# A change to a kernel

A Trainium2 kernel in raw Bass. Each change is traced through the code before it is run; then its result is given, and at the end why.

## The inputs

The reference program's inputs, by name, type and shape:

~~~text
x: float32 [8, 512, 256]
ctx_1024: float32 [8, 512, 256]
mask_BxS2_bf1: bool [8, 512]
L0_attn_W_q: float32 [256, 256]
L0_attn_W_k: float32 [256, 256]
L0_attn_W_v: float32 [256, 256]
L0_attn_W_g: float32 [256, 256]
L0_attn_W_o: float32 [256, 256]
L0_attn_log_decay: float32 [256]
L0_xattn_Wq: float32 [256, 1024]
L0_xattn_bq: float32 [1024]
L0_xattn_Wk: float32 [256, 1024]
L0_xattn_bk: float32 [1024]
L0_xattn_Wv: float32 [256, 1024]
L0_xattn_bv: float32 [1024]
L0_xattn_Wo: float32 [1024, 256]
L0_xattn_bo: float32 [256]
L0_ffn_fast_b: float32 [16, 16]
L0_ffn_w_fc: float32 [1024, 256]
L0_ffn_w_proj: float32 [256, 1024]
L0_ffn_u: float32 [1024, 16]
L0_ffn_v: float32 [16, 256]
L0_ffn_gate: float32 []
~~~

## The kernel

This version passes the check below. Parts that the changes do not touch are left out, as marked.

~~~python
from contextlib import ExitStack
import concourse.bass as bass
from concourse import mybir
ACT = mybir.ActivationFunctionType
ALU = mybir.AluOpType
AX = mybir.AxisListType
F32 = mybir.dt.float32
F32R = mybir.dt.float32r
F16 = mybir.dt.float16
BF16 = mybir.dt.bfloat16
U8 = mybir.dt.uint8
P = 128
B, T, D = 8, 512, 256
DK = D // P
NT = T // P
# ... lines 16 to 18 left out
PAIRS = HEADS // 2
HALF = PAIRS // 2
# ... lines 21 to 47 left out
def decoder_layer(nc, a, out):
    x1_dram = nc.dram_tensor("x1_scratch", [D, B * T], F32, kind="Internal").ap()
    y2_dram = nc.dram_tensor("y2_scratch", [D, B * T], F32, kind="Internal").ap()
    with ExitStack() as whole:
        def sb(ctx, name, shape, dt):
            return ctx.enter_context(nc.sbuf_tensor(name, shape, dt))
        def sem(name):
            return whole.enter_context(nc.semaphore(name))
# ... lines 56 to 66 left out
        ps = whole.enter_context(nc.psum_tensor("ps", [P, 8, T], F32))
# ... lines 68 to 70 left out
        with ExitStack() as attention:
# ... lines 72 to 78 left out
            with ExitStack() as ctx:
                ca = cross_attention_phase(block, ctx, sb, sem, a, c, ps, x1_dram, y2_dram, la, f)
        ffn_phase(block, f, ca, c, sem, y2_dram, out)
class Tail:
    pass
class FeedForward:
    RH = 4
    def __init__(self, ctx, sb, named_sem, c, ps):
        def sem(name):
            return named_sem("c_" + name)
# ... lines 89 to 91 left out
        self.y3, self.sq3 = (sb(ctx, n, [P, DK, T], F32) for n in ("y3", "sq3"))
        self.est2, self.inv2, self.rs2, self.y3_sum = (sb(ctx, n, [P, T], F32) for n in ("est2", "inv2", "rs2", "y3_sum"))
        self.tern = sb(ctx, "tern_r", [P, HK, D], F32R)
        y2_odd, x2_odd = (sb(ctx, n, [P, DK, T], F32) for n in ("y2_odd", "x2_odd"))
        self.w_hi = sb(ctx, "wfc_hi", [P, DK, HID], F32R)
        self.w_lo = sb(ctx, "wfc_lo", [P, DK, HID], F32R)
        y2_even, x2_even = (sb(ctx, n, [P, DK, T], F32) for n in ("y2_even", "x2_even"))
        self.y2, self.x2 = (y2_even, y2_odd), (x2_even, x2_odd)
        with ExitStack() as first:
            self.first_sum, self.first_rs = (sb(first, n, [P, T], F32) for n in ("first_sum", "first_rs"))
            self.first_sq = sb(first, "first_sq", [P, DK, T], F32)
        self.first_est, self.first_inv = self.first_sq[:, 0], self.first_sq[:, 1]
        self.x_hi, self.x_lo = zip(*((sb(ctx, "cx_hi" + n, [P, DK, T], F32R), sb(ctx, "cx_lo" + n, [P, DK, T], F32R))
# ... lines 105 to 115 stand in the diff
        self.sq2_out, self.sq2_sum_out, self.var2_ps, self.est2_out, self.rs2_out, self.x2_out, self.x_split = sems(
            "sq2_out", "sq2_sum_out", "var2_ps", "est2_out", "rs2_out", "x2_out", "x_split")
        self.h_ps, self.relu_out, self.hi_out, self.rr_out, self.lo_out, self.p_ps, self.y3_out = sems(
            "h_ps", "relu_out", "hi_out", "rr_out", "lo_out", "p_ps", "y3_out")
        self.HIDDEN = [ps[:, i, :] for i in (3, 6, 1, 2)]
        self.STAT2_FIRST, self.STAT2, self.STAT3 = ps[:, 3, :], ps[:, 0, :], ps[:, 5, :]
        self.OUT = (ps[:, 4, :], ps[:, 7, :])
    def stat2(self, b):
        return self.STAT2_FIRST if isinstance(b, int) and b == 0 else self.STAT2
    def squares2(self, b):
        return (self.first_sq, self.first_sum) if isinstance(b, int) and b == 0 else (self.sq2, self.sq2_sum)
    def norm2(self, b):
# ... lines 128 to 135 left out
    def weights_lo(self, dve, k):
        dve.wait_ge(self.w_round, k + 1)
        dve.tensor_tensor(self.w_lo[:, k], self.c["wfc"][:, k], f32(self.w_hi[:, k]), ALU.subtract).then_inc(
            self.w_split, 1)
    def ternary(self, pool):
        pool.tensor_copy(self.tern[:], self.c["tern"][:]).then_inc(self.tern_out, 1)
# ... lines 142 to 161 left out
    def sum_squares2(self, dve, b, first):
# ... lines 163 to 165 left out
        sq, total = self.squares2(b)
        dve.tensor_tensor(total[:], sq[:, 0], sq[:, 1], ALU.add).then_inc(self.sq2_sum_out, 1)
# ... lines 168 to 171 left out
    def inverse_root(self, dve, stat, norm, est_out, rs_out, b):
        est, inv, rs = norm
        dve.wait_ge(est_out, 3 * b + 3)
        dve.scalar_tensor_tensor(out=rs, in0=stat, scalar=self.c["eps"][:, 0:1], in1=inv, op0=ALU.add,
                                 op1=ALU.mult).then_inc(rs_out, 1)
        dve.wait_ge(rs_out, 2 * b + 1)
        dve.scalar_tensor_tensor(out=rs, in0=rs, scalar=-3.0, in1=est, op0=ALU.add,
# ... lines 179 to 192 left out
    def split2_lo(self, dve, b, par):
        dve.wait_ge(self.x_split, 2 * b + 1)
        dve.tensor_tensor(self.x_lo[par][:], self.x2[par][:], f32(self.x_hi[par][:]), ALU.subtract).then_inc(
            self.x_split, 1)
def linear_attention_phase(block, ctx, sb, named_sem, a, c, ps, x1_dram):
    def sem(name):
        return named_sem("a_" + name)
# ... lines 200 to 256 left out
    est_out, rs_out, x1_out, stored = sem("est_out"), sem("rs_out"), sem("x1_out"), sem("stored")
# ... lines 258 to 264 left out
    def _(sp):
# ... lines 266 to 287 left out
        def load_and_store(b, par):
            sp.wait_ge(y_out, 2 * b - 2)
            sp.dma_start(x[:, par], batch_cols(a["xT"], b)).then_inc(x_in[par], 16)
            if b >= 3:
                sp.wait_ge(x1_out, b - 2)
                sp.dma_start(batch_cols(x1_dram, b - 3), x1[:]).then_inc(stored, 16)
# ... lines 294 to 297 left out
        sp.wait_ge(stored, 16)
        sp.dma_start(c["raw"][:, 0], batch_cols(x1_dram, 0)).then_inc(raw_in, 16)
        sp.wait_ge(x1_out, B - 2)
        sp.dma_start(batch_cols(x1_dram, B - 3), x1[:]).then_inc(stored, 16)
        def store_x1(b):
            sp.wait_ge(x1_out, b + 1)
            sp.dma_start(batch_cols(x1_dram, b), x1[:]).then_inc(stored, 16)
        la.store_x1 = store_x1
    @block.gpsimd
    def _(pool):
        pool.wait_ge(x_in[1], 16)
        for i, w in enumerate(("wq", "wk", "wv")):
# ... lines 310 to 313 left out
            for j in range(CHUNKS):
# ... lines 315 to 317 left out
                pool.tensor_tensor(c[w + "_lo"][part], stage[part], f32(c[w + "_hi"][part]),
                                   ALU.subtract).then_inc(stage_split, 1)
        for k in range(DK):
# ... lines 321 to 323 left out
            pool.tensor_tensor(wfc[:, k], above[:, k], wfc[:, k], ALU.subtract).then_inc(f_step, 1)
# ... lines 325 to 327 left out
            pool.tensor_tensor(c["wfc"][:, k], c["wfc"][:, k], wfc[:, k], ALU.add).then_inc(f_step, 1)
        for k in range(DK):
# ... lines 330 to 332 left out
            pool.tensor_tensor(c["tern"][:, rows], c["tern"][:, rows], wpr[:, rows], ALU.subtract).then_inc(f_step, 1)
# ... lines 334 to 392 left out
    def _(dve):
# ... lines 394 to 396 left out
        def split_x(b, par):
# ... lines 398 to 402 left out
            dve.tensor_tensor(x_lo[:, par], x[:, par], f32(x_hi[:, par]), ALU.subtract).then_inc(x_split, 1)
        def split_weight(i, w, src):
            dve.tensor_copy(w_hi[w][:], src).then_inc(w_split, 1)
            dve.wait_ge(w_split, 2 * i + 1)
            dve.tensor_tensor(w_lo[w][:], src, f32(w_hi[w][:]), ALU.subtract).then_inc(w_split, 1)
# ... lines 408 to 418 left out
        for j in range(5):
            dve.tensor_scalar(nbit[:], bits[:, j, :], -1.0, 1.0, ALU.mult, ALU.add).then_inc(pow_step, 1)
            n += 1
            dve.wait_ge(pow_step, n)
            dve.scalar_tensor_tensor(out=factor[:], in0=bits[:, j, :], scalar=decay[:, j:j + 1],
                                     in1=nbit[:], op0=ALU.mult, op1=ALU.add).then_inc(pow_step, 1)
# ... lines 425 to 432 left out
        def finish_y(b, par):
            for m in range(DK):
# ... lines 435 to 437 left out
                dve.scalar_tensor_tensor(out=y[:, m], in0=x[:, par, m], scalar=2.0, in1=VY[:, m],
                                         op0=ALU.mult, op1=ALU.add).then_inc(y_out, 1)
# ... lines 440 to 442 left out
            dve.tensor_tensor(tile_sum[:], y[:, 0], y[:, 1], ALU.add).then_inc(y_sum_out, 1)
        def sum_squares(b):
            dve.wait_ge(sq_out, b + 1)
            dve.wait_ge(mean_ps, b + 1)
            dve.tensor_tensor(tile_sum[:], sq[:, 0], sq[:, 1], ALU.add).then_inc(sq_sum_out, 1)
        def subtract_mean(b):
# ... lines 449 to 453 left out
            dve.tensor_tensor(dev[:], y[:], mean, ALU.subtract).then_inc(dev_out, 1)
# ... lines 455 to 461 left out
        def root(b):
# ... lines 463 to 465 left out
            dve.scalar_tensor_tensor(out=rs[:], in0=ST, scalar=c["eps"][:, 0:1], in1=inv[:], op0=ALU.add,
                                     op1=ALU.mult).then_inc(rs_out, 1)
            dve.wait_ge(rs_out, 2 * b + 1)
            dve.scalar_tensor_tensor(out=rs[:], in0=rs[:], scalar=-3.0, in1=est[:], op0=ALU.add,
                                     op1=ALU.mult).then_inc(rs_out, 1)
        def scale_x1(b):
            dve.wait_ge(rs_out, 2 * b + 2)
            if not (isinstance(b, int) and b == 0):
                dve.wait_ge(stored, 16 * b)
# ... lines 475 to 481 left out
        def split_gated(b):
# ... lines 483 to 487 left out
            dve.tensor_tensor(og_lo[:], og[:], f32(og_hi[:]), ALU.subtract).then_inc(og_split, 1)
# ... lines 489 to 536 left out
        def sum_out_weights():
            dve.wait_ge(f_abs, 2)
            dve.tensor_reduce(psc[:], wabs[:].rearrange("p k (j n) -> p n (k j)", n=D), AX.X,
                              ALU.add).then_inc(f_sum, 1)
# ... lines 541 to 545 left out
        dve.tensor_tensor(scale[:], wabs[:, 0], wabs[:, 1], ALU.add).then_inc(f_sum, 1)
# ... lines 547 to 555 left out
    def _(pe):
# ... lines 557 to 562 left out
        def project(bank, w, r_hi, r_lo, m):
            return split_matmul(pe, bank, [(w_hi[w][:, k, m * P:(m + 1) * P], w_lo[w][:, k, m * P:(m + 1) * P],
                                            r_hi[:, k], r_lo[:, k]) for k in range(DK)])
        def queries(b, par):
            if not (isinstance(b, int) and b == 0):
                pe.wait_ge(gate_used, b)
            for m in range(DK):
                project(QO[:, m], "M", x_hi[:, par], x_lo[:, par], m).then_inc(qm_ps, 1)
        def outputs(b):
            pe.wait_ge(og_split, 2 * b + 2)
            pe.wait_ge(v_out, 2 * b + 2)
            for m in range(DK):
                project(VY[:, m], "WoT", og_hi, og_lo, m).then_inc(y_ps, 1)
        def gates(b, par):
# ... lines 577 to 579 left out
            for m in range(DK):
                mm = project(G[:, m], "WgT", x_hi[:, par], x_lo[:, par], m)
# ... lines 582 to 683 left out
    la.raw_in, la.vec_in, la.f_step, la.stored, la.stage_split = raw_in, vec_in, f_step, stored, stage_split
    la.qm_ps, la.g_out, la.s_out, la.gate_used, la.y_out, la.rs_out = qm_ps, g_out, s_out, gate_used, y_out, rs_out
    return la
def cross_attention_phase(block, ctx, sb, named_sem, a, c, ps, x1_dram, y2_dram, la, f):
    def sem(name):
        return named_sem("b_" + name)
    ca = Tail()
# ... lines 691 to 693 left out
    att_hi, att_lo = (sb(ctx, "att_" + n, [P, HALF, T], F32R) for n in ("hi", "lo"))
# ... lines 695 to 698 left out
    acc, acc_lo = sb(ctx, "acc", [P, 2, T], F32), sb(ctx, "acc_lo", [P, 2, T], F16)
    acc_hi = sb(ctx, "acc_hi", [P, 2, T], F16)
    prob = sb(ctx, "prob", [P, NT, 2, T], F32)
# ... lines 702 to 709 left out
    mcol = sb(ctx, "mcol", [P, NT], F32)
    sb(ctx, "spare_end", [P, NT, P - 4], F32)
    nmx = sb(ctx, "nmx", [P, 2, NT, 2], F32R)
    ones_r = sb(ctx, "ones_r", [P, P], F32R)
    ones_h = sb(ctx, "ones_h", [P, DH], F16)
    wo = c["wo"]
    wo_sum, wo_mean = (sb(ctx, n, [P, PAIRS], F32) for n in ("wo_sum", "wo_mean"))
    bo = sb(ctx, "bo_centred", [P, DK], F32)
    x_in, ctx_in, mask_in, mcol_in, res_in = (sem(n) for n in ("x_in", "ctx_in", "mask_in", "mcol_in", "res_in"))
    consts, mask_done, mcol_out = sem("consts"), sem("mask_done"), sem("mcol_out")
    x_rounded, x_split, c_rounded, c_split = sem("x_rounded"), sem("x_split"), sem("c_rounded"), sem("c_split")
    q_ps, q_hi_out, q_lo_out = sem("q_ps"), sem("q_hi_out"), sem("q_lo_out")
    k_ps, k_hi_out, k_lo_out = sem("k_ps"), sem("k_hi_out"), sem("k_lo_out")
    smax_ps, nm_out, row_in = sem("smax_ps"), sem("nm_out"), [sem("row_in_even"), sem("row_in_odd")]
    st_ps, exp_out, pv_ps, pvc_out, acc_out = sem("st_ps"), sem("exp_out"), sem("pv_ps"), sem("pvc_out"), sem("acc_out")
    sum_hi_out, sum_lo_out = sem("sum_hi_out"), sem("sum_lo_out")
    den_ps, log_out, recip0_out = sem("den_ps"), sem("log_out"), sem("recip0_out")
    wo_split = sem("wo_split")
    wo_summed, wo_centred, bo_ps, bo_centred = sem("wo_summed"), sem("wo_centred"), sem("bo_ps"), sem("bo_centred")
    newton, norm_out, att_hi_out, att_out = sem("newton"), sem("norm_out"), sem("att_hi_out"), sem("att_out")
    v_ps, v_out, o_ps, o_out, stored = sem("v_ps"), sem("v_out"), sem("o_ps"), sem("o_out"), sem("stored")
    OWN = (slice(0, DH), slice(DH, P))
    SCORE = (ps[:, 0:2, :], ps[:, 2:4, :])
    SMAX = (ps[:, 4:6, :], ps[:, 6:8, :])
    FIRST_KEY, FIRST_QUERY = (ps[:, 2, :], ps[:, 3, :]), (ps[:, 6, :], ps[:, 0, :])
    FIRST_SMAX = (FIRST_KEY, FIRST_QUERY)
# ... lines 736 to 742 stand in the diff
    def _(sp):
        def load_masks(b):
            sp.dma_start(mask_u8[:], row_of(a["mask"], b).partition_broadcast(P)).then_inc(mask_in, 16)
            cols = a["mask_cols"][b] if isinstance(b, int) else \
                a["mask_cols"][bass.ds(b, 1)].rearrange("b p k -> (b p) k")
            sp.dma_start(mcol_u8[:], cols).then_inc(mcol_in, 16)
        def load_context(b):
            sp.wait_ge(c_split, b)
            sp.dma_start(raw_c, batch_cols(a["cT"], b)).then_inc(ctx_in, 16)
        def load_inputs(b):
            sp.wait_ge(x_split, b)
            sp.dma_start(raw_x, batch_cols(x1_dram, b)).then_inc(x_in, 16)
# ... lines 755 to 758 left out
        def store(b):
            sp.wait_ge(o_out, 4 * b + 4)
            sp.dma_start(batch_cols(y2_dram, b), y2[:]).then_inc(stored, 16)
        def load_residual(b):
            if not (isinstance(b, int) and b == 0):
                sp.wait_ge(stored, 16 * b)
            sp.dma_start(y2[:], batch_cols(x1_dram, b)).then_inc(res_in, 16)
        def load_norm(b):
            sp.wait_ge(stored, 16 * b + 16)
# ... lines 768 to 802 left out
        sp.wait_ge(la.stored, 16 * B)
# ... lines 804 to 809 left out
    def _(pool):
        def add_key_tiles(g, kt, first):
            total = acc[:]
            pool.wait_ge(exp_out, 4 * g + kt + 1)
            if kt == 1:
                if not first:
                    pool.wait_ge(sum_lo_out, g)
                pool.tensor_tensor(total, prob[:, 0], prob[:, 1], ALU.add).then_inc(acc_out, 1)
            else:
                pool.wait_ge(acc_out, 3 * g + kt - 1)
                pool.tensor_tensor(total, total, prob[:, kt], ALU.add).then_inc(acc_out, 1)
        EDGE = 16
        flat, flat_hi = (t[:].rearrange("p h t -> p (h t)") for t in (acc, acc_hi))
        def high_sums(g, first):
            pool.wait_ge(acc_out, 3 * g + 3)
            if not first:
                pool.wait_ge(den_ps, g)
            pool.tensor_tensor(flat_hi[:, :EDGE], flat[:, :EDGE], c["ones_w"][:, :EDGE], ALU.mult).then_inc(sum_hi_out, 1)
            pool.tensor_copy(flat_hi[:, EDGE:], flat[:, EDGE:]).then_inc(sum_hi_out, 1)
        def low_sums(g):
            pool.wait_ge(sum_hi_out, 2 * g + 2)
            pool.tensor_tensor(acc_lo[:], acc[:], acc_hi[:], ALU.subtract).then_inc(sum_lo_out, 1)
        def split_x(b):
            pool.wait_ge(x_rounded, b + 1)
            pool.tensor_tensor(x_lo[:], raw_x, f32(x_hi[:]), ALU.subtract).then_inc(x_split, 1)
        def split_c(b):
            pool.wait_ge(c_rounded, b + 1)
            pool.tensor_tensor(c_lo[:], raw_c, f32(c_hi[:]), ALU.subtract).then_inc(c_split, 1)
        def centre_output_weight(half):
            rows = slice(half * HALF, half * HALF + HALF)
            means = wo_mean[:, rows].rearrange("p (k o) -> p k o", o=1).to_broadcast([P, HALF, D])
            pool.wait_ge(wo_summed, 2)
            pool.tensor_tensor(wo[:, rows], wo[:, rows], means, ALU.subtract).then_inc(wo_centred, 1)
        def split_output_weight(half):
            rows = slice(half * HALF, half * HALF + HALF)
            pool.wait_ge(wo_centred, half + 1)
            pool.tensor_copy(wo_hi[:, rows], wo[:, rows]).then_inc(wo_split, 1)
            pool.wait_ge(wo_split, 2 * half + 1)
            pool.tensor_tensor(wo_lo[:, rows], wo[:, rows], f32(wo_hi[:, rows]), ALU.subtract).then_inc(wo_split, 1)
# ... lines 849 to 854 stand in the diff
                add_key_tiles(g, 2, False)
                add_key_tiles(g, 3, False)
                high_sums(g, first and p == 0)
                low_sums(g)
                if first and p == HALF:
                    centre_output_weight(1)
# ... lines 861 to 869 stand in the diff
        pool.tensor_copy(c_hi[:], raw_c).then_inc(c_rounded, 1)
        split_c(0)
        pool.tensor_copy(x_hi[:], raw_x).then_inc(x_rounded, 1)
        split_x(0)
        pool.wait_ge(la.gate_used, B)
        pool.memset(f32(shift[:]), 0.0).then_inc(consts, 1)
        centre_output_weight(0)
        pool.wait_ge(la.y_out, 2 * B)
        split_output_weight(0)
        batch(0, True, False)
        with pool.Fori(1, B - 1) as b:
# ... lines 881 to 883 left out
    def _(act):
        def exps(b, g, i, first):
# ... lines 886 to 888 left out
            if not first:
                if i == 0:
                    act.wait_ge(pv_ps, g)
                act.wait_ge(acc_out, 3 * g - 3 + max(i, 1))
            act.activation(prob[:, i].rearrange("p h t -> p (h t)"), SCORE[i % 2].rearrange("p h t -> p (h t)"),
                           ACT.Exp, scale=SCALE, bias=mcol[:, i:i + 1]).then_inc(exp_out, 1)
        def values_copied(g, par, first):
# ... lines 896 to 898 left out
            act.activation(pvc[:, par], PV, ACT.Copy).then_inc(pvc_out, 1)
        def reciprocal_estimate(g, first):
            act.wait_ge(den_ps, g + 1)
            if not first:
                act.wait_ge(newton, 2 * g)
            act.activation(recip0[:], DEN, ACT.Ln).then_inc(log_out, 1)
            act.wait_ge(log_out, g + 1)
            act.activation(recip0[:], recip0[:], ACT.Exp, scale=-1.0).then_inc(recip0_out, 1)
        def attended_hi(b, g, p, first):
            act.wait_ge(norm_out, g + 1)
            if p == HALF:
# ... lines 910 to 912 left out
            act.activation(att_hi[:, p % HALF], DEN, ACT.Identity, bias=c["bv"][:, p:p + 1]).then_inc(att_hi_out, 1)
# ... lines 914 to 916 left out
        def queries_hi(g, p, bank=QUERY):
            act.wait_ge(q_ps, g + 1)
            act.activation(q_hi[:, p % 2], bank, ACT.Identity, bias=c["bq"][:, p:p + 1]).then_inc(q_hi_out, 1)
        def values_out(b, tiles, banks=VAL):
            for i in tiles:
                kt, n = divmod(i, 2)
                act.wait_ge(v_ps, 8 * b + i + 1)
                act.activation(v[:, kt, n * T:(n + 1) * T], banks[i % 2], ACT.Copy).then_inc(v_out, 1)
        def round_x(b):
            act.wait_ge(x_in, 16 * b)
            act.wait_ge(q_ps, PAIRS * b)
# ... lines 928 to 932 left out
        def batch(b, first, last):
            for p in range(PAIRS):
# ... lines 935 to 946 left out
                if first and p == 1:
                    act.wait_ge(la.stored, 16 * B)
                if p > 0:
                    attended_hi(b, g - 1, p - 1, first)
                elif not first:
                    attended_hi(b - 1, g - 1, PAIRS - 1, False)
# ... lines 953 to 960 left out
                if last and p == HALF:
# ... lines 962 to 981 left out
        def last_reciprocal():
            reciprocal_estimate(PAIRS * B - 1, False)
        def last_attended():
            attended_hi(B - 1, PAIRS * B - 1, PAIRS - 1, False)
        ca.last_reciprocal_estimate, ca.last_attended_hi = last_reciprocal, last_attended
    @block.vector
    def _(dve):
        tiles_scored = dve.alloc_register("tiles_scored")
        def prepare_mask(b, first):
# ... lines 991 to 993 left out
            dve.tensor_scalar(mask[:], mask_u8[:], 1.0, -MASKED, ALU.subtract, ALU.mult).then_inc(mask_done, 1)
        def prepare_mask_columns(b, first):
            dve.wait_ge(mcol_in, 16 * b + 16)
            if not first:
                dve.wait_ge(exp_out, 4 * PAIRS * b)
            dve.tensor_scalar(mcol[:], mcol_u8[:], 1.0, -MASKED, ALU.subtract, ALU.mult).then_inc(mcol_out, 1)
        def negated_maxima(b, g, p):
            if p == 0:
                dve.wait_ge(mask_done, b + 1)
            for t in range(NT):
# ... lines 1004 to 1008 left out
                for h in range(2):
                    dve.tensor_tensor_reduce(junk[:, t % 2, h], SMAX[t % 2][:, h], mask[:], -1.0, -LOWEST, ALU.add,
                                             ALU.min, nmx[:, p % 2, t, h:h + 1]).then_inc(nm_out, 1)
        def first_maxima(t):
            dve.wait_ge(smax_ps, t + 1)
            for h in range(2):
                dve.tensor_tensor_reduce(junk[:, t % 2, h], FIRST_SMAX[t % 2][h], mask[:], -1.0, -LOWEST, ALU.add,
                                         ALU.min, nmx[:, 0, t, h:h + 1]).then_inc(nm_out, 1)
        def reciprocal(g):
            dve.wait_ge(recip0_out, g + 1)
            dve.tensor_tensor(DEN, DEN, recip0[:], ALU.mult).then_inc(newton, 1)
            dve.wait_ge(newton, 2 * g + 1)
            dve.scalar_tensor_tensor(out=DEN, in0=DEN, scalar=2.0, in1=recip0[:], op0=ALU.subtract,
                                     op1=ALU.mult).then_inc(newton, 1)
        def normalise(g, p):
            dve.wait_ge(newton, 2 * g + 2)
            dve.wait_ge(pvc_out, g + 1)
            dve.scalar_tensor_tensor(out=DEN, in0=pvc[:, p % 2], scalar=-1.0, in1=DEN, op0=ALU.mult,
                                     op1=ALU.mult).then_inc(norm_out, 1)
        def attended_lo(g, p):
            dve.wait_ge(att_hi_out, g + 1)
            dve.scalar_tensor_tensor(out=att_lo[:, p % HALF], in0=DEN, scalar=c["bv"][:, p:p + 1],
                                     in1=f32(att_hi[:, p % HALF]), op0=ALU.add, op1=ALU.subtract).then_inc(att_out, 1)
        def keys_lo(g, p, bank=KEY):
            dve.wait_ge(k_hi_out, g + 1)
            dve.scalar_tensor_tensor(out=k_lo[:, p % 2], in0=bank, scalar=c["bk"][:, p:p + 1],
                                     in1=f32(k_hi[:, p % 2]), op0=ALU.add, op1=ALU.subtract).then_inc(k_lo_out, 1)
        def queries_lo(g, p, bank=QUERY):
            dve.wait_ge(q_hi_out, g + 1)
            dve.scalar_tensor_tensor(out=q_lo[:, p % 2], in0=bank, scalar=c["bq"][:, p:p + 1],
                                     in1=f32(q_hi[:, p % 2]), op0=ALU.add, op1=ALU.subtract).then_inc(q_lo_out, 1)
        def projected_out(b, half, tiles=range(DK), banks=OUT):
            for m in tiles:
                if m == 0 and half == 0:
                    dve.wait_ge(res_in, 16 * b + 16)
                if m == 0 and half == 1:
                    dve.wait_ge(o_out, 2 * DK * b + DK)
                dve.wait_ge(o_ps, DK * (2 * b + half) + m + 1)
                if half == 0:
                    dve.scalar_tensor_tensor(out=y2[:, m], in0=banks[m], scalar=bo[:, m:m + 1],
# ... lines 1049 to 1054 stand in the diff
                nxt = not (last and p == PAIRS - 1)
                nxt2 = not (last and p >= PAIRS - 2)
                p2 = (p + 2) % PAIRS
                pn, bn = (p + 1, b) if p < PAIRS - 1 else (0, b + 1)
                if nxt:
                    negated_maxima(bn, g + 1, pn)
                if p == PAIRS - 2 and not last:
                    prepare_mask(b + 1, False)
                if p == PAIRS - 1 and not last:
# ... lines 1064 to 1073 stand in the diff
                if last and p == 0:
                    f.weights_lo(dve, 0)
                    f.weights_lo(dve, 1)
                    f.sum_squares2(dve, 0, True)
                if p == 0 and not first:
                    projected_out(b - 1, 1)
                if last and p == HALF:
                    f.root2(dve, 0)
                    projected_out(b, 0, (0,))
                    f.scale2(dve, 0, 0)
                    projected_out(b, 0, (1,))
                    f.split2_hi(dve, 0, 0)
                elif p == HALF:
# ... lines 1087 to 1098 left out
        dve.tensor_tensor(bo[:], c["bo"][:], ps[:, 1, 0:1].to_broadcast([P, DK]), ALU.subtract).then_inc(bo_centred, 1)
# ... lines 1100 to 1105 left out
        dve.tensor_reduce(wo_sum[:], wo[:], AX.X, ALU.add).then_inc(wo_summed, 1)
# ... lines 1107 to 1118 left out
        def last_reciprocal():
            reciprocal(PAIRS * B - 1)
            normalise(PAIRS * B - 1, PAIRS - 1)
        ca.last_reciprocal = last_reciprocal
        ca.last_attended_lo = lambda: attended_lo(PAIRS * B - 1, PAIRS - 1)
        ca.last_projected = lambda m: projected_out(B - 1, 1, (m,), LAST_OUT)
    @block.tensor
    def _(pe):
# ... lines 1127 to 1134 left out
        def queries(b, g, p, bank=QUERY):
            if p == 0:
                pe.wait_ge(x_split, b + 1)
            heads(bank, "wq", x_hi, x_lo, p).then_inc(q_ps, 1)
        def key_scores(g, p, kt):
            par, cols, banks = p % 2, slice(kt * P, (kt + 1) * P), SCORE[kt % 2]
            if kt == 0:
# ... lines 1142 to 1146 left out
            if kt == 0:
# ... lines 1148 to 1156 left out
        def max_scores(g, p, t):
            par, toks = p % 2, slice(t * P, (t + 1) * P)
            for h in range(2):
                mm = pe.matmul(SMAX[t % 2][:, h], q_hi[OWN[h], par, toks], k_hi[OWN[h], par], start=True, stop=True)
            mm.then_inc(smax_ps, 1)
        def weighted_values(g, p, tiles):
            for kt in tiles:
                if kt == 0:
                    pe.wait_ge(exp_out, 4 * g + 3)
                for h in range(2):
                    cols = slice((2 * p + h) * DH, (2 * p + h + 1) * DH)
                    mm = pe.matmul(PV[OWN[h], :], v[:, kt, cols], prob[:, kt, h, :],
                                   start=(kt == 0), stop=(kt == NT - 1))
            if tiles[-1] == NT - 1:
                mm.then_inc(pv_ps, 1)
        def sums(g):
            for n, part in enumerate((acc_hi, acc_lo)):
                pe.wait_ge((sum_hi_out, sum_lo_out)[n], (2 * g + 2, g + 1)[n])
                for h in range(2):
                    mm = pe.matmul(DEN[OWN[h], :], ones_h[:], part[:, h, :], start=(n == 0), stop=(n == 1))
            mm.then_inc(den_ps, 1)
        def values(b, tiles, banks=VAL):
            for i in tiles:
                kt, n = divmod(i, 2)
                if i >= 2:
                    pe.wait_ge(v_out, 8 * b + i - 1)
                split_matmul(pe, banks[i % 2], [
                    (c_hi[:, k, kt * P:(kt + 1) * P], c_lo[:, k, kt * P:(kt + 1) * P],
                     c["wv_hi"][:, k, n * T:(n + 1) * T], c["wv_lo"][:, k, n * T:(n + 1) * T])
                    for k in range(DK)]).then_inc(v_ps, 1)
        def project(b, half, first, banks=OUT):
            if first:
                pe.wait_ge(wo_split, 2 * half + 2)
            pe.wait_ge(att_out, PAIRS * b + HALF * half + HALF - 1)
            for m in range(DK):
                cols = slice(m * P, (m + 1) * P)
                for i in range(HALF):
                    p = HALF * half + i
                    if m == 0 and i == HALF - 1:
                        pe.wait_ge(att_out, PAIRS * b + p + 1)
                    pe.matmul(banks[m], wo_hi[:, p, cols], att_hi[:, i], start=(i == 0), stop=False)
                    pe.matmul(banks[m], wo_lo[:, p, cols], att_hi[:, i], start=False, stop=False)
                    mm = pe.matmul(banks[m], wo_hi[:, p, cols], att_lo[:, i], start=False, stop=(i == HALF - 1))
                mm.then_inc(o_ps, 1)
        def batch(b, first, last):
            for p in range(PAIRS):
# ... lines 1203 to 1207 left out
                if not head:
                    pe.wait_ge(pvc_out, g)
                key_scores(g, p, 0)
                if nxt:
# ... lines 1212 to 1214 left out
                    if p == 1 and not first:
                        pe.wait_ge(o_out, 2 * DK * b - 1)
                    if p == HALF + 1:
                        pe.wait_ge(o_out, 2 * DK * b + 1)
# ... lines 1219 to 1223 left out
                if last and p == HALF + 1:
                    pe.wait_ge(f.rs2_out, 1)
                key_scores(g, p, 1)
                if nxt:
                    pe.wait_ge(q_lo_out, g + 2)
                    if p == 1 and not first:
                        pe.wait_ge(o_out, 2 * DK * b)
                    if p == HALF + 1:
                        pe.wait_ge(o_out, 2 * DK * b + DK)
                    max_scores(g + 1, pn, 1)
                pe.wait_ge(exp_out, 4 * g + 1)
# ... lines 1235 to 1238 left out
                pe.wait_ge(exp_out, 4 * g + 2)
# ... lines 1240 to 1244 left out
                if not head:
                    if nxt:
                        pe.wait_ge(nm_out, 8 * g + 14)
                    sums(g - 1)
                weighted_values(g, p, (1, 2))
                pe.wait_ge(exp_out, 4 * g + 4)
# ... lines 1251 to 1257 left out
                if p == 0 and not first:
                    project(b - 1, 1, True)
                if last and p == HALF:
                    f.var2_first(pe)
                if p == HALF:
                    project(b, 0, first)
# ... lines 1264 to 1290 left out
        first_max_scores(2)
        values(0, (5,), FIRST_VAL)
        pe.wait_ge(nm_out, 4)
        first_max_scores(3)
        values(0, (6,), FIRST_VAL)
        values(0, (7,), FIRST_VAL)
        pe.wait_ge(la.rs_out, 2 * B - 1)
        pe.wait_ge(consts, 3)
        batch(0, True, False)
        with pe.Fori(1, B - 1) as b:
            batch(b, False, False)
        batch(B - 1, False, True)
        def last_sums():
            pe.wait_ge(att_out, PAIRS * B - 1)
            sums(PAIRS * B - 1)
        ca.last_sums = last_sums
        ca.last_project = lambda: project(B - 1, 1, False, LAST_OUT)
    ca.acc_out, ca.pvc_out, ca.o_out, ca.stored, ca.exp_out = acc_out, pvc_out, o_out, stored, exp_out
    return ca
def ffn_phase(block, f, ca, c, named_sem, y2_dram, out):
    def sem(name):
        return named_sem("c_" + name)
    mean3_ps, dev3_out, sq3_out, var3_ps = sem("mean3_ps"), sem("dev3_out"), sem("sq3_out"), sem("var3_ps")
    est3_out, rs3_out, x3_out = sem("est3_out"), sem("rs3_out"), sem("x3_out")
    y3_sum_out, sq3_sum_out = sem("y3_sum_out"), sem("sq3_sum_out")
    pscale, RH, HIDDEN, OUT, STAT2, STAT3 = c["pscale"], f.RH, f.HIDDEN, f.OUT, f.STAT2, f.STAT3
    r, rr, h_hi, h_lo = f.r, f.rr, f.h_hi, f.h_lo
    y3, dev3, sq3, x3, y3_sum, sq3_sum = f.y3, f.dev3, f.sq3, f.x3, f.y3_sum, f.sq3_sum
    HALVES = (slice(0, T // 2), slice(T // 2, T))
    LAST_STAT = tuple(bank[:, cols] for bank, cols in zip((STAT2, STAT3), HALVES))
    LAST_OUT = tuple([bank[:, cols] for bank in banks] for banks, cols in zip((OUT, HIDDEN[:2]), HALVES))
    @block.sync
    def _(sp):
        def load(b):
            sp.wait_ge(f.x2_out, b - 1)
            sp.wait_ge(ca.stored, 16 * b + 16)
            sp.dma_start(f.y2[b % 2][:], batch_cols(y2_dram, b)).then_inc(f.y_in[b % 2], 16)
        def store(b):
            sp.wait_ge(x3_out, b + 1)
            sp.dma_start(batch_cols(out, b), x3[:]).then_inc(f.stored, 16)
# ... lines 1331 to 1336 left out
        for j, cols in enumerate(HALVES):
            sp.wait_ge(x3_out, B + j)
            sp.dma_start(batch_cols(out, B - 1)[:, :, cols], x3[:, :, cols]).then_inc(f.stored, 16)
        sp.wait_ge(f.stored, 16 * (B + 1))
    @block.scalar
    def _(act):
        def norm3_root(b, first):
            f.norm_root(act, STAT3, (f.est3[:], f.inv3[:]), var3_ps, est3_out, rs3_out, b, first)
        def hidden(b, i, first):
            n = HK * b + i
            act.wait_ge(f.h_ps, n + 1)
            act.activation(r[:, i % RH, :], HIDDEN[i % RH], ACT.Relu).then_inc(f.relu_out, 1)
            act.wait_ge(f.relu_out, n + 1)
# ... lines 1350 to 1372 stand in the diff
            if last:
                norm3_root(b - 1, second)
            hidden(b, 7, first)
            if not (first or last):
                norm3_root(b - 1, second)
        batch(0, 0, True, False, False)
        batch(1, 1, False, True, False)
        with act.Fori(2, B - 3, 2) as i:
            batch(i, 0, False, False, False)
            batch(i + 1, 1, False, False, False)
        batch(B - 2, 0, False, False, False)
        batch(B - 1, 1, False, False, True)
        def last_squares(j, cols):
            act.wait_ge(dev3_out, B + j)
            act.activation(sq3[:, :, cols], dev3[:, :, cols], ACT.Square).then_inc(sq3_out, 1)
# ... lines 1388 to 1402 left out
    def _(dve):
        def sum_y3(b, first):
# ... lines 1405 to 1407 left out
            dve.tensor_tensor(y3_sum[:], y3[:, 0], y3[:, 1], ALU.add).then_inc(y3_sum_out, 1)
        def sum_squares3(b, first):
            dve.wait_ge(dev3_out, b + 1)
            dve.tensor_tensor(sq3[:], dev3[:], dev3[:], ALU.mult).then_inc(sq3_out, 1)
# ... lines 1412 to 1414 left out
            dve.tensor_tensor(sq3_sum[:], sq3[:, 0], sq3[:, 1], ALU.add).then_inc(sq3_sum_out, 1)
        def hidden_lo(b, i):
# ... lines 1417 to 1419 left out
            dve.tensor_tensor(h_lo[:, i, :], rr[:, i % RH, :], f32(h_hi[:, i, :]), ALU.subtract).then_inc(f.lo_out, 1)
        def residual(b, par, first):
            for m in range(DK):
# ... lines 1423 to 1425 left out
                dve.scalar_tensor_tensor(out=y3[:, m], in0=OUT[m], scalar=pscale[:, m:m + 1],
                                         in1=f.x2[par][:, m], op0=ALU.mult, op1=ALU.add).then_inc(f.y3_out, 1)
        def deviate3(b, first):
# ... lines 1429 to 1431 left out
            dve.tensor_tensor(dev3[:], y3[:], STAT3.rearrange("p (o t) -> p o t", o=1).to_broadcast([P, DK, T]),
                              ALU.subtract).then_inc(dev3_out, 1)
        def root3(b):
            f.inverse_root(dve, STAT3, (f.est3[:], f.inv3[:], f.rs3[:]), est3_out, rs3_out, b)
        def scale3(b, first):
            if not first:
                dve.wait_ge(f.stored, 16 * b)
            dve.scalar_tensor_tensor(out=x3[:], in0=dev3[:], scalar=-0.5, in1=f.both(f.rs3[:]), op0=ALU.mult,
                                     op1=ALU.mult).then_inc(x3_out, 1)
        def batch(b, par, first, second, last):
            if not first:
                residual(b - 1, 1 - par, second)
                sum_y3(b - 1, second)
            hidden_lo(b, 0)
# ... lines 1446 to 1463 stand in the diff
                    ca.last_projected(0)
                f.scale2(dve, b + 1, 1 - par)
            hidden_lo(b, 6)
            if first:
                ca.last_projected(1)
            if not last:
                f.split2_hi(dve, b + 1, 1 - par)
            if last:
                root3(b - 1)
            hidden_lo(b, 7)
            if not last:
# ... lines 1475 to 1486 left out
        def last_residual(j, cols):
            for m in range(DK):
# ... lines 1489 to 1491 left out
                dve.scalar_tensor_tensor(out=y3[:, m, cols], in0=LAST_OUT[j][m], scalar=pscale[:, m:m + 1],
                                         in1=f.x2[1][:, m, cols], op0=ALU.mult, op1=ALU.add).then_inc(f.y3_out, 1)
# ... lines 1494 to 1496 left out
            dve.tensor_tensor(y3_sum[:, cols], y3[:, 0, cols], y3[:, 1, cols], ALU.add).then_inc(y3_sum_out, 1)
        def last_deviation(j, cols):
# ... lines 1499 to 1502 left out
            dve.tensor_tensor(dev3[:, :, cols], y3[:, :, cols], mean, ALU.subtract).then_inc(dev3_out, 1)
        def last_sum_squares(j, cols):
# ... lines 1505 to 1507 left out
            dve.tensor_tensor(sq3_sum[:, cols], sq3[:, 0, cols], sq3[:, 1, cols], ALU.add).then_inc(sq3_sum_out, 1)
        def last_normalise(j, cols):
            f.inverse_root(dve, LAST_STAT[j], (f.est3[:, cols], f.inv3[:, cols], f.rs3[:, cols]), est3_out, rs3_out,
                           B - 1 + j)
            if j == 0:
                dve.wait_ge(f.stored, 16 * (B - 1))
            rs = f.rs3[:, cols].rearrange("p (o t) -> p o t", o=1).to_broadcast([P, DK, T // 2])
            dve.scalar_tensor_tensor(out=x3[:, :, cols], in0=dev3[:, :, cols], scalar=-0.5, in1=rs, op0=ALU.mult,
# ... lines 1516 to 1526 left out
    def _(pe):
        def var2(b):
            pe.wait_ge(f.sq2_sum_out, b + 1)
            pe.wait_ge(f.rs2_out, 2 * b)
            pe.matmul(STAT2, c["mean_w"][:], f.sq2_sum[:], start=True, stop=True).then_inc(f.var2_ps, 1)
# ... lines 1532 to 1539 left out
        def hidden(b, par, i, first):
            if i == 0:
                pe.wait_ge(f.x_split, 2 * b + 2)
            if not (first and i < RH):
                pe.wait_ge(f.relu_out, HK * b + i - RH + 1)
            cols = slice(i * P, (i + 1) * P)
            split_matmul(pe, HIDDEN[i % RH], [(f.w_hi[:, k, cols], f.w_lo[:, k, cols], f.x_hi[par][:, k],
                                               f.x_lo[par][:, k]) for k in range(DK)]).then_inc(f.h_ps, 1)
        def project(b, m, tiles):
            for k in tiles:
                pe.wait_ge(f.lo_out, HK * b + k + 1)
                w = f.tern[:, k, m * P:(m + 1) * P]
                pe.matmul(OUT[m], w, h_hi[:, k, :], start=(k == 0), stop=False)
                mm = pe.matmul(OUT[m], w, h_lo[:, k, :], start=False, stop=(k == HK - 1))
            if tiles[-1] == HK - 1:
                mm.then_inc(f.p_ps, 1)
        def project_half(j, m, tiles):
            for k in tiles:
                pe.wait_ge(f.lo_out, HK * (B - 1) + k + 1)
                w = f.tern[:, k, m * P:(m + 1) * P]
                pe.matmul(LAST_OUT[j][m], w, h_hi[:, k, HALVES[j]], start=(k == 0), stop=False)
                mm = pe.matmul(LAST_OUT[j][m], w, h_lo[:, k, HALVES[j]], start=False, stop=(k == HK - 1))
# ... lines 1562 to 1579 stand in the diff
            if first:
                pe.wait_ge(f.tern_out, 1)
            else:
# ... lines 1583 to 1593 stand in the diff
                    project_half(0, m, range(0, 6))
                project_half(1, 0, range(0, 6))
                for m in range(DK):
                    project_half(0, m, (6, 7))
                project_half(1, 1, range(0, 6))
                for m in range(DK):
                    project_half(1, m, (6, 7))
            else:
                for m in range(DK):
                    project(b, m, range(0, 6))
                var3(b - 1)
            if not last:
                for m in range(DK):
                    project(b, m, (6, 7))
            if first:
                pe.wait_ge(ca.o_out, 2 * DK * B)
# ... lines 1610 to 1660 left out
~~~

## The check

Each version is built for the chip and then run in the instruction-level simulator with its race detector on. The run must end, and the outputs must be finite and agree with the reference within bounds. A version can fail by a data race, a semaphore race, a deadlock, NaN or inf, wrong values, a read of memory that it has not written, or a refusal by the build. The simulator fills memory that was never written with NaN and refuses most reads of bytes that still belong to an earlier tile.

## Change 1, to the kernel above

~~~diff
--- before.py
+++ after.py
@@ -105,11 +105,12 @@
                                      for n in ("_even", "_odd")))
         self.sq2 = sb(ctx, "sq2", [P, DK, T], F32)
         self.sq2_sum, self.sq3_sum = (sb(ctx, n, [P, T], F32) for n in ("sq2_sum", "sq3_sum"))
-        self.dev3, self.x3 = (sb(ctx, n, [P, DK, T], F32) for n in ("dev3", "x3"))
+        sb(ctx, "attended_hi", [P, HALF * T], F32)
         self.est3, self.inv3, self.rs3 = (sb(ctx, n + "3", [P, T], F32) for n in ("est", "inv", "rs"))
         sb(ctx, "attention_tail", [P, 18 * T], F32)
+        self.rr = sb(ctx, "relu2", [P, self.RH, T], F32)
+        self.dev3, self.x3 = (sb(ctx, n, [P, DK, T], F32) for n in ("dev3", "x3"))
         self.r = sb(ctx, "relu", [P, self.RH, T], F32)
-        self.rr = sb(ctx, "relu2", [P, self.RH, T], F32)
         self.h_hi, self.h_lo = (sb(ctx, "h_" + n, [P, HK, T], F32R) for n in ("hi", "lo"))
         self.y_in = sems("y_in_even", "y_in_odd")
         self.stored, self.w_round, self.w_split, self.tern_out = sems("stored", "w_round", "w_split", "tern_out")
@@ -736,7 +737,7 @@
     PV, KEY, QUERY, DEN = ps[:, 0, :], ps[:, 2, :], ps[:, 6, :], ps[:, 5, :]
     FIRST_VAL, VAL = (ps[:, 4, :], ps[:, 5, :]), (ps[:, 4, :], ps[:, 7, :])
     OUT = (ps[:, 4, :], ps[:, 7, :])
-    LAST_OUT = f.HIDDEN[:2]
+    LAST_OUT = (f.HIDDEN[0], DEN)
     def per_pair(b, p):
         return b * PAIRS + p
     @block.sync
@@ -849,6 +850,10 @@
         def batch(b, first, last):
             for p in range(PAIRS):
                 g = per_pair(b, p)
+                if last and p == PAIRS - 1:
+                    pool.wait_ge(q_ps, PAIRS * B)
+                    f.ternary(pool)
+                    break
                 add_key_tiles(g, 1, first and p == 0)
                 if p == PAIRS - 2 and not last:
                     split_x(b + 1)
@@ -861,9 +866,6 @@
                     split_output_weight(1)
                 if p == PAIRS - 3 and not last:
                     split_c(b + 1)
-                if last and p == PAIRS - 1:
-                    pool.wait_ge(q_ps, PAIRS * B)
-                    f.ternary(pool)
         pool.memset(f32(ones_r[:]), 1.0).then_inc(consts, 1)
         pool.memset(ones_h[:], 1.0).then_inc(consts, 1)
         pool.wait_ge(la.raw_in, 32)
@@ -1049,6 +1051,21 @@
                                              in1=y2[:, m], op0=ALU.add, op1=ALU.add).then_inc(o_out, 1)
                 else:
                     dve.tensor_tensor(y2[:, m], banks[m], y2[:, m], ALU.add).then_inc(o_out, 1)
+        total = f.y3
+        def last_key_sums(g):
+            dve.wait_ge(exp_out, 4 * g + 2)
+            dve.tensor_tensor(total[:], prob[:, 0], prob[:, 1], ALU.add).then_inc(acc_out, 1)
+            for kt in (2, 3):
+                dve.wait_ge(exp_out, 4 * g + kt + 1)
+                dve.wait_ge(acc_out, 3 * g + kt - 1)
+                dve.tensor_tensor(total[:], total[:], prob[:, kt], ALU.add).then_inc(acc_out, 1)
+        def last_high_sums(g):
+            dve.wait_ge(acc_out, 3 * g + 3)
+            dve.wait_ge(den_ps, g)
+            dve.tensor_copy(acc_hi[:], total[:]).then_inc(sum_hi_out, 2)
+        def last_low_sums(g):
+            dve.wait_ge(sum_hi_out, 2 * g + 2)
+            dve.tensor_tensor(acc_lo[:], total[:], acc_hi[:], ALU.subtract).then_inc(sum_lo_out, 1)
         def batch(b, first, last):
             for p in range(PAIRS):
                 g = per_pair(b, p)
@@ -1064,10 +1081,15 @@
                     prepare_mask_columns(b + 1, False)
                 if last and p == PAIRS - 1:
                     f.split2_lo(dve, 0, 0)
+                    last_key_sums(g)
                 if not (first and p == 0):
                     reciprocal(g - 1)
                     normalise(g - 1, (p - 1) % PAIRS)
+                    if last and p == PAIRS - 1:
+                        last_high_sums(g)
                     attended_lo(g - 1, (p - 1) % PAIRS)
+                if last and p == PAIRS - 1:
+                    last_low_sums(g)
                 if nxt2:
                     keys_lo(g + 2, p2)
                     queries_lo(g + 2, p2)
@@ -1350,23 +1372,24 @@
             if i == 0 and not first:
                 act.wait_ge(f.p_ps, 2 * b)
             act.activation(h_hi[:, i, :], r[:, i % RH, :], ACT.Square).then_inc(f.hi_out, 1)
+            if first and i == 0:
+                act.wait_ge(ca.acc_out, 3 * PAIRS * B)
             if not (first and i < RH):
                 act.wait_ge(f.lo_out, n - RH + 1)
             act.activation(rr[:, i % RH, :], r[:, i % RH, :], ACT.Square).then_inc(f.rr_out, 1)
         def batch(b, par, first, second, last):
-            if first:
-                act.wait_ge(ca.acc_out, 3 * PAIRS * B)
             hidden(b, 0, first)
             hidden(b, 1, first)
+            if first:
+                ca.last_reciprocal_estimate()
             if not last:
                 f.norm2_square(act, b + 1, 1 - par)
-            for i in (2, 3, 4):
-                hidden(b, i, first)
-            if first:
-                ca.last_reciprocal_estimate()
-            hidden(b, 5, first)
+            hidden(b, 2, first)
+            hidden(b, 3, first)
             if first:
                 ca.last_attended_hi()
+            hidden(b, 4, first)
+            hidden(b, 5, first)
             if not last:
                 f.norm2_root(act, b + 1, False)
             hidden(b, 6, first)
@@ -1446,18 +1469,18 @@
             hidden_lo(b, 1)
             if not last:
                 f.sum_squares2(dve, b + 1, False)
+            if first:
+                ca.last_reciprocal()
             hidden_lo(b, 2)
             if not first:
                 deviate3(b - 1, second)
             hidden_lo(b, 3)
+            if first:
+                ca.last_attended_lo()
             if not first:
                 sum_squares3(b - 1, second)
             hidden_lo(b, 4)
-            if first:
-                ca.last_reciprocal()
             hidden_lo(b, 5)
-            if first:
-                ca.last_attended_lo()
             if not last:
                 f.root2(dve, b + 1)
                 if first:
@@ -1562,18 +1585,21 @@
             if tiles[-1] == HK - 1:
                 mm.then_inc(f.p_ps, 1)
         def batch(b, par, first, second, last):
-            for i in (0, 1, 2, 3):
+            for i in (0, 1, 2):
                 hidden(b, par, i, first)
+            if first:
+                ca.last_sums()
+            hidden(b, par, 3, first)
             if not first:
                 mean3(b - 1, second)
             hidden(b, par, 4, first)
-            if first:
-                ca.last_sums()
-                pe.wait_ge(ca.pvc_out, PAIRS * B)
-            if not last:
+            if not (first or last):
                 var2(b + 1)
             hidden(b, par, 5, first)
             hidden(b, par, 6, first)
+            if first:
+                pe.wait_ge(ca.pvc_out, PAIRS * B)
+                var2(b + 1)
             if last:
                 var3(b - 1)
             hidden(b, par, 7, first)
@@ -1583,11 +1609,11 @@
                 pe.wait_ge(f.y3_out, 2 * b)
             if first:
                 for m in range(DK):
-                    project(b, m, range(0, 4))
-                pe.wait_ge(f.relu_out, 6)
+                    project(b, m, range(0, 2))
+                pe.wait_ge(f.relu_out, 5)
                 ca.last_project()
                 for m in range(DK):
-                    project(b, m, range(4, 6))
+                    project(b, m, range(2, 6))
             elif last:
                 pe.wait_ge(f.relu_out, HK * b + 6)
                 for m in range(DK):
~~~

### Trace

1. The diff, hunk by hunk.
- SBUF list: a pad `attended_hi` of `HALF * T` fp32 takes the old place of `dev3`, `x3`. `rr` moves in front of `r`, with `dev3`, `x3` between them.
- `LAST_OUT` becomes `(f.HIDDEN[0], DEN)`, banks 3 and 5 instead of 3 and 6.
- Pool batch: in the last pair of the last batch it runs only `f.ternary` and breaks; its adds, `high_sums` and `low_sums` are gone.
- The two Pool lines at the old place are removed.
- Vector: new `last_key_sums`, `last_high_sums`, `last_low_sums`, using `f.y3`, `prob`, `acc_hi`, `acc_lo`, and incrementing `acc_out`, `sum_hi_out`, `sum_lo_out`.
- Vector batch calls them at the last pair.
- ACT feed-forward batch 0: the `acc_out` wait moves to before the first `rr` write; the last reciprocal and `last_attended_hi` come earlier.
- Vector feed-forward batch: `last_reciprocal` and `last_attended_lo` come earlier.
- PE: `last_sums` comes after hidden tile 2, `var2(1)` after tile 6, and the projections are cut at tile 2 with a wait on `relu_out` 5.

2. Sizes. `T` is 512 and `NT` 4. The value columns are two runs of `T` over heads in pairs of `P`, so `PAIRS` is 8 and `HALF` 4. The last pair has g = 63. The pad is 8192 bytes and so are `dev3` plus `x3`, so the list grows by 8192 bytes. The start addresses and total stand in left-out lines, so the sum cannot be formed.

3. `LAST_OUT` on bank 5. Could `DEN` still be read when the last projection writes it? `project` waits `att_out` up to 64 at m = 0, i = 3, and `attended_lo` is the last reader of `DEN`. The m = 1 matmuls follow on the PE queue, where matmuls complete in program order. Bank 3 holds hidden tiles 0 and 4, and `pe.wait_ge(f.relu_out, 5)` covers the latter. Later use of both banks stands behind `pe.wait_ge(ca.o_out, 2 * DK * B)`. Nothing is left open here.

4. Feed-forward order. Does the early `last_sums` starve? It waits `att_out` 63, given by Vector in the last attention pair, and `sum_hi_out` 128, `sum_lo_out` 64. Vector adds 2 to `sum_hi_out` at once, which replaces the two Pool increments. ACT after hidden tiles 0 and 1 waits `den_ps` 64, and PE needs no relu before tile 4. `var2(1)` after tile 6 needs `relu_out` 3 and `sq2_sum_out`, both issued before ACT's `norm2_root`. `last_attended_hi` needs `norm_out` 64 from `last_reciprocal` after `hidden_lo(1)`. No cycle shows.

5. `rr` and `r`. The first `rr` write waits `acc_out` 192, the total of all key adds, so the last `prob` reads by Vector lie before it. `r` and `h_hi` are now written before that wait, but behind `h_ps`, which follows all attention matmuls. What shares their bytes is in left-out lines, as is what shares `f.y3`.

6. Operands of the new Vector instructions. The `tensor_tensor` adds have fp32 SBUF inputs of shape `[P, 2, 512]`, and `acc_hi`, `acc_lo` are fp16 of the same shape. `last_high_sums` waits `den_ps` 63, so the earlier `acc_hi` and `acc_lo` matmul reads are done. These are legal.

7. The semaphore `acc_out`. Before, only Pool incremented it, three per pair in its own order. Now Pool gives 1 to 189 (pairs 0 to 62) and Vector gives three more. Is Vector's first increment ordered after Pool's last?
- Pool for g = 62: kt 1 gives 187, kt 2 gives 188 (after `exp_out` 251), kt 3 gives 189 (after `exp_out` 252 and `acc_out` 188). Then `high_sums(62)` waits `acc_out` 189.
- Vector: `dve.wait_ge(exp_out, 4 * g + 2)` is `exp_out` 254, that is exps 0 and 1 of g = 63.
- ACT: `act.wait_ge(acc_out, 3 * g - 3 + max(i, 1))` gives 187 for i = 0 and 187 for i = 1. Only i = 2 asks 188 and i = 3 asks 189.
So `exp_out` 254 needs just Pool's kt 1 add of pair 62. The kt 2 and kt 3 adds may still be in flight when Vector runs its first add.

8. Could another chain order Vector behind Pool's kt 3? Before `last_key_sums` Vector does `split2_lo`, which waits on `x_split` of the feed-forward part. The chain through the sums, `reciprocal(62)` waiting `recip0_out` 63, hence `den_ps` 63 and Pool's `sum_lo_out` 63, is written after `last_key_sums`. Vector's preceding pair only reaches `reciprocal(61)`.
On PE, `sums(62)` stands after `pe.wait_ge(exp_out, 4 * g + 2)` with g = 63, so PE reaches exp 254's scores without it. `pvc_out` 63 and `pv_ps` 63 depend on `exp_out` 252, not on Pool's adds. ACT's `reciprocal_estimate(62)` needs those same `sums(62)`, so it cannot come before exp 1 without a deadlock. The printed lines give no order; a few waits near `exps` and `key_scores` are left out.

9. Consequence. With `acc_out` at 187, Vector's increment can bring it to 188 before Pool's kt 2, or to 189 before kt 3. ACT's wait for 188 before writing `prob[:, 2]`, Pool's own wait for 188, ACT's wait for 189 and `high_sums(62)`'s wait for 189 can each be met by either engine's increment. That lets `acc` be read early and `prob` be overwritten early as well.
In likely times, the Trainium skill's page on the GPSIMD engine puts a two-input add at about twice the Vector engine's time, and two Pool adds remain while ACT does two exps, so the overlap is not far-fetched.

10. `sum_hi_out` and `sum_lo_out` also change engine, but Vector's increments there follow `den_ps` 63, which follows Pool's increments for pair 62. Those are ordered.

11. Weighing. The space, aliasing and PSUM moves show no fault in printed lines. The unordered increments of `acc_out` from two engines are a property of the program, so they should be met by the detector as soon as the last pair runs; the ensuing data conflicts on `acc` and `prob` come after it. The forecast is a semaphore race on `acc_out`.

Verdict before the run: it fails with a semaphore race (chance of passing: 17 in 100).

### Result

The version failed with a semaphore race.

~~~text
SemaphoreRace: DVE (I-4079) increments semaphore 198:b_acc_out from 189 to 190 and is not ordered after Pool (I-2277)'s wait for it >= 188, which can be met by Pool (I-2274) (incremented it to 188) and also by this update: on hardware the wait may pass after either.
~~~

## Trying a fix

Steps 7 to 9 of the trace already found this fault. The message's DVE increment from 189 to 190 is the first add of `last_key_sums`; Pool's wait for 188 and its increment to 188 belong to pair 62. Vector must first wait for 189, Pool's whole count.

~~~diff
--- before.py
+++ after.py
@@ -1054,4 +1054,5 @@
         total = f.y3
         def last_key_sums(g):
+            dve.wait_ge(acc_out, 3 * g)
             dve.wait_ge(exp_out, 4 * g + 2)
             dve.tensor_tensor(total[:], prob[:, 0], prob[:, 1], ALU.add).then_inc(acc_out, 1)
~~~

The new wait is for 189, reached only when all Pool adds through pair 62 are done. Vector's increments then follow every increment that the waits for 187, 188 and 189 count. Pool's last add needs only `exp_out` 252 and its own 188, so no cycle appears. No space is added. The remaining risk is a hidden aliasing fault around `f.y3`, `r` or the earlier `f.ternary`, whose neighbours stand in left-out lines. Chance of passing: 77 in 100.

The patched version passed the check.

The pass confirms the cause: with the wait for 189, Vector's increments follow all that Pool's and ACT's waits for up to 189 count, so the fault is cured; no chip run was made. "Vector must first wait for 189" is too strong: that wait is one cure with the shared semaphore; a separate one would also do. Given up is the overlap of Vector's first add with Pool's last two adds of pair 62.

## Why change 1 failed

An increment that a wait for at least a count did not count is safe when it is ordered after that wait, or after the increments that the wait counted; ordered after neither, and able to meet the wait in place of one that it counted, it races. The rule comes from how such a wait works: it sees a number, not who raised it. Before the change Pool alone incremented `acc_out`, in its own order. By the code a chip could be harmed (not run): ACT's third exp could overwrite `prob[:, 2]` while Pool reads it.

The trace in hindsight. The forecast of a semaphore race on `acc_out` was right. Step 7 decided it, and step 8 looked for another chain and found none; the result settles its doubt about the left-out lines for the wait that the message names. One phrase in step 5 is false: "which follows all attention matmuls". The first `h_ps` precedes `ca.last_sums()` and `ca.last_project()` on PE. Step 1 also miscounts: the diff removes three Pool lines at the old place, the `if` among them, not two; nothing rested on it. Steps 2 and 5 rested on unprinted layout, on which the patched version's pass found no fault; step 9's timing was an estimate.

To carry over. When the last round of a counted job moves to another engine but keeps its semaphore, check that the new engine's first increment is ordered after every wait still pending on the old engine's last counts, or after the increments that those waits count.
